# Equivariant graph message-passing layer followed by a top-2 mixture-of-experts layer

A Trainium2 kernel in raw Bass, and a series of changes to it. Each change is traced through the code, then its result is given.

The first block loads 49 tiles of 128 node rows into `X`, prepares index tables for the sorted edges, takes layer-norm statistics with `bn_stats`, and passes each normalised tile through transpose, copy and matmul to write `h_table` and add a first residual to `X`. The second block walks 98 groups of 2048 edges and sums messages into `y_sums`, with a tile-by-tile fallback chosen by `flag`. The later blocks project the sums, normalise again, route each node to two of eight experts and store `X`. Each engine runs its own function in a block; two-deep buffers alternate through `in_pairs`, and counted semaphores order the engines. On the Vector engine, `Chain` attaches an increment to an instruction and waits for it before the next dependent one.

## The inputs

The reference program's inputs, by name, type and shape:

~~~text
x: float32 [6250, 256]
src: int32 [200000]
dst: int32 [200000]
edge_attr_4: float32 [200000, 4]
edge_attr_8: float32 [200000, 8]
node_vec1: float32 [6250, 1]
L0_gnn_W_sc0: float32 [64, 64]
L0_gnn_W_sc1: float32 [64, 64]
L0_gnn_W_lin1_0: float32 [64, 64]
L0_gnn_W_lin1_1: float32 [64, 64]
L0_gnn_fc_w0: float32 [8, 64]
L0_gnn_fc_w1: float32 [64, 256]
L0_gnn_W_lin2_0: float32 [128, 64]
L0_gnn_W_lin2_1: float32 [128, 64]
L0_ffn_router_w: float32 [8, 256]
L0_ffn_w1: float32 [8, 256, 256]
L0_ffn_b1: float32 [8, 256]
L0_ffn_w2: float32 [8, 256, 256]
L0_ffn_b2: float32 [8, 256]
~~~

## The kernel

This version passes the check below. Parts that the changes do not touch are left out, as marked.

~~~python
from contextlib import ExitStack
import numpy as np
import concourse.bass as bass
from concourse import mybir
F32 = mybir.dt.float32
I32 = mybir.dt.int32
U32 = mybir.dt.uint32
ALU = mybir.AluOpType
ACT = mybir.ActivationFunctionType
AX = mybir.AxisListType
P = 128
N, E = 6250, 200000
MUL, NB, RN = 64, 8, 64
D = 4 * MUL
Y = 2 * D
NT = -(-N // P)
NPAD = NT * P
SUBS, QS = 4, 4
WIN = QS * P
GROUP = SUBS * WIN
GT = SUBS * QS
NG = -(-E // GROUP)
EPAD = NG * GROUP
RANKS = P // SUBS
NE, TOPK = 8, 2
CH = 512
EPS = 1e-5
SKIP = 1.0e6
C_S = float(np.float32(np.sin(np.pi / 8.0)))
C_X = float(np.float32(np.cos(np.pi / 8.0)))
INV_M = 1.0 / np.sqrt(MUL)
OUT_SCALE = float(C_X / np.sqrt(2 * MUL) / np.sqrt(16.0) / np.sqrt(RN))
INV_SQRT3 = float(1.0 / np.sqrt(3.0))
def since(eng, sem, value):
    if not isinstance(value, int) or value > 0:
        eng.wait_ge(sem, value)
def in_pairs(eng, count, body):
    body(0, 0, 0)
    body(1, 1, 0)
    with eng.Fori(1, count // 2) as i:
        body(2 * i, 0, i)
        body(2 * i + 1, 1, i)
    if count % 2:
        body(count - 1, 0, count // 2)
class Chain:
    def __init__(self, eng, sem):
        self.eng, self.sem, self.count = eng, sem, 0
    def then(self, ins):
        self.count += 1
        ins.then_inc(self.sem, 1)
        self.eng.wait_ge(self.sem, self.count)
def gnn_moe(nc, x, z, src, dst, dst_nat, firsts, sh, e8, w_sc0, w_sc1, w_l10, w_l11, fc0, fc1, w_l20, w_l21,
            router_t, w1, b1, w2, b2, out):
    h_table = nc.dram_tensor("h_table", (NPAD, D), F32, kind="Internal").ap()
    y_sums = nc.dram_tensor("y_sums", (NPAD, Y), F32, kind="Internal").ap()
    comb_rows = nc.dram_tensor("comb_rows", (NE, NPAD), F32, kind="Internal").ap()
    with ExitStack() as whole:
        def sb(name, shape, dt=F32, ctx=whole):
            return ctx.enter_context(nc.sbuf_tensor(name, shape, dt))
        windows = ExitStack()
        X = sb("X", [P, NT, D])
# ... lines 62 to 74 left out
        flag = sb("flag", [1, 1], I32, windows)
        def stats_to_rstd(dve, st, tmp, chain, sqrt_in, sqrt_out):
            m1, q1, m2, q2 = st[:, :, 1], st[:, :, 2], st[:, :, 4], st[:, :, 5]
            chain.then(dve.tensor_tensor(mean[:, :], m1, m2, ALU.add))
            chain.then(dve.tensor_tensor(tmp[:, :], m1, m2, ALU.subtract))
            chain.then(dve.tensor_scalar(mean[:, :], mean[:, :], 0.5, None, ALU.mult))
            chain.then(dve.scalar_tensor_tensor(tmp[:, :], tmp[:, :], D / 4.0, tmp[:, :], ALU.mult, ALU.mult))
            chain.then(dve.tensor_tensor(tmp[:, :], tmp[:, :], q1, ALU.add))
            dve.tensor_tensor(tmp[:, :], tmp[:, :], q2, ALU.add).then_inc(sqrt_in, 1)
            dve.wait_ge(sqrt_out, 1)
            chain.then(dve.reciprocal(rstd[:, :], rstd[:, :]))
        with ExitStack() as c1:
            def s1(name, shape, dt=F32):
                return sb(name, shape, dt, c1)
            def sem(name):
                return c1.enter_context(nc.semaphore(name))
            CHUNKS, PER = 7, NT // 7
# ... lines 92 to 109 left out
            tps = [c1.enter_context(nc.psum_tensor(f"tps{u}", [P, 512], F32)) for u in range(2)]
            lin_ps, sc_ps = ([c1.enter_context(nc.psum_tensor(f"{name}{u}", [P, 512], F32)) for u in range(2)] for name in ("lin_ps", "sc_ps"))
            base_ps = c1.enter_context(nc.psum_tensor("base_ps", [P, 512], F32))
            col_ps = c1.enter_context(nc.psum_tensor("col_ps", [P, 512], F32))
# ... lines 114 to 116 left out
            pool_step = sem("pool_step")
            dve_step, var_ready, std_ready = sem("dve_step"), sem("var_ready"), sem("std_ready")
            const_ready, z_ready = sem("const_ready"), sem("z_ready")
            xn_ready, tr_ready, xnT_ready, lin_ready = sem("xn_ready"), sem("tr_ready"), sem("xnT_ready"), sem("lin_ready")
            h_ready, x_done = sem("h_ready"), sem("x_done")
            h_out = [sem(f"h_out{u}") for u in range(2)]
            spread_ready, spread_ps, bad_ready = sem("spread_ready"), sem("spread_ps"), sem("bad_ready")
            with nc.Block() as block:
                @block.sync
                def _(sp):
                    sp.dma_start(dst_a[:, :], bass.AP(dst_nat.tensor, 0, [[GROUP, NG], [1, GROUP + 1]])).then_inc(dst_in, 16)
                    sp.dma_start(dst_i[:, :], dst).then_inc(dst_in, 16)
                    sp.dma_start(base_i[0:NG, :, :], firsts).then_inc(dst_in, 16)
                    xt = x.rearrange("(t p) d -> p t d", p=P)
                    for c in range(CHUNKS):
                        sp.dma_start(X[:, c * PER:(c + 1) * PER, :], xt[:, c * PER:(c + 1) * PER, :]).then_inc(x_in[c], 16)
                    def store(t, u, _k):
                        sp.wait_ge(h_ready, t + 1)
                        sp.dma_start(h_table[bass.ds(t * P, P), :], hrow[u][:, :, :].rearrange("p a b -> p (a b)")).then_inc(h_out[u], 16)
                    in_pairs(sp, NT, store)
                    sp.wait_ge(h_out[0], 16 * (NT - NT // 2))
                    sp.wait_ge(h_out[1], 16 * (NT // 2))
                @block.gpsimd
                def _(pool):
                    chain = Chain(pool, pool_step)
                    pool.memset(wlin[:, :, :], 0.0).then_inc(w_zero, 1)
                    chain.then(pool.memset(ident[:, :], 0.0))
                    pool.memset(ones[:, :], 1.0)
                    chain.then(pool.affine_select(out=ident[:, :], in_=ident[:, :], compare_op=ALU.not_equal, fill=1.0,
                                                  base=0, pattern=[[-1, P]], channel_multiplier=1))
                    chain.then(pool.iota(riota[:, :, :], [[0, SUBS], [1, RANKS]], base=0, channel_multiplier=0,
                                         allow_small_or_imprecise_dtypes=True))
                    for j in range(SUBS):
                        chain.then(pool.iota(rcol[j * RANKS:(j + 1) * RANKS, :], [[1, 1]], base=0, channel_multiplier=1,
                                             allow_small_or_imprecise_dtypes=True))
                    pool.sem_inc(pool_const, 1)
                @block.scalar
                def _(act):
                    act.dma_start(zcol[:, :], z).then_inc(z_in, 16)
                    act.wait_ge(w_zero, 1)
                    for b, (top, bottom) in enumerate((((w_l10, w_sc0), (w_l11, w_sc1)), ((w_l11, w_sc1), (w_l11, w_sc1)))):
                        for half, ws in enumerate((top, bottom)):
                            for k, w in enumerate(ws):
                                lo = k * P + half * MUL
                                act.dma_start(wlin[half * MUL:(half + 1) * MUL, b, lo:lo + MUL], w).then_inc(w_in, 16)
                    act.wait_ge(const_ready, 1)
                    act.wait_ge(var_ready, 1)
                    act.activation(rstd[:, :], tmp[:, :], ACT.Sqrt, bias=eps_col[:, 0:1], scale=1.0 / D).then_inc(std_ready, 1)
                    def h_of(t, u, k):
                        act.wait_ge(lin_ready, t + 1)
                        since(act, h_out[u], 16 * k)
                        act.activation(hrow[u][:, :, :], lin_ps[u][:, 0:2 * P].rearrange("p (a b) -> p a b", a=2), ACT.Copy,
                                       scale=z_h[:, bass.ds(t, 1)]).then_inc(h_ready, 1)
                    def body(t, u, k):
                        act.wait_ge(tr_ready, t + 1)
                        since(act, lin_ready, t - 1)
                        act.copy(xnT[u][:, :], tps[u][:, 0:2 * P]).then_inc(xnT_ready, 1)
                        if not isinstance(t, int) or t > 1:
                            h_of(t - 2, u, k - 1)
                    act.wait_ge(z_ready, 2)
                    in_pairs(act, NT, body)
                    h_of(NT - 2, 1, NT // 2 - 1)
                    h_of(NT - 1, 0, NT // 2)
                @block.tensor
                def _(pe):
                    pe.wait_ge(pool_const, 1)
                    pe.wait_ge(spread_ready, 1)
                    pe.matmul(base_ps[:, 0:NG * SUBS], ones[:, :], diag[:, :, :], start=True, stop=True)
                    for k in range(2):
                        pe.matmul(col_ps[:, k * P:k * P + NG], spread[:, k, :, :], ident[:, 0:NG],
                                  start=True, stop=True)
                    pe.wait_ge(bad_ready, 1)
                    pe.matmul(base_ps[0:1, 511:512], bad[:, 2:3], ones[:, 0:1], start=True, stop=True).then_inc(spread_ps, 1)
                    pe.wait_ge(w_in, 16 * 8)
                    def lin(t, u):
                        pe.wait_ge(xnT_ready, t + 1)
                        since(pe, h_ready, t - 1)
                        since(pe, x_done, t - 1)
                        for k, to in enumerate((lin_ps, sc_ps)):
                            for b in range(2):
                                last = pe.matmul(to[u][:, b * P:(b + 1) * P], xnT[u][:, b * P:(b + 1) * P], wlin[:, b, k * P:(k + 1) * P],
                                                 start=True, stop=True)
                        last.then_inc(lin_ready, 1)
                    def body(t, u, k):
                        pe.wait_ge(xn_ready, t + 1)
                        since(pe, xnT_ready, t - 1)
                        for b in range(2):
                            last = pe.transpose(tps[u][:, b * P:(b + 1) * P], xn[u][:, 2 * b:2 * b + 2, :], ident[:, :])
                        last.then_inc(tr_ready, 1)
                        if not isinstance(t, int) or t > 0:
                            lin(t - 1, 1 - u)
                    in_pairs(pe, NT, body)
                    lin(NT - 1, 0)
                @block.vector
                def _(dve):
                    chain = Chain(dve, dve_step)
                    dve.memset(eps_col[:, :], EPS).then_inc(const_ready, 1)
                    dve.wait_ge(z_in, 16)
                    dve.tensor_scalar(z_h[:, :], zcol[:, :], INV_M, None, ALU.mult).then_inc(z_ready, 1)
                    dve.tensor_scalar(z_s[:, :], zcol[:, :], INV_M * C_S, None, ALU.mult).then_inc(z_ready, 1)
                    chain.then(dve.memset(bad[:, :], 0.0))
                    dve.wait_ge(dst_in, 16 * 3)
                    chain.then(dve.memset(base_f[:, :, :], 0.0))
                    chain.then(dve.tensor_copy(base_f[0:NG, :, :], base_i[0:NG, :, :]))
                    chain.then(dve.memset(base_f[0:1, 0, 0:1], 0.0))
                    chain.then(dve.tensor_tensor(diff[:, :], dst_a[:, 1:GROUP + 1], dst_a[:, 0:GROUP], ALU.subtract))
                    chain.then(dve.tensor_reduce(bad[0:NG, 0:1], diff[:, :], AX.X, ALU.min))
                    chain.then(dve.tensor_tensor(diff[:, 0:SUBS], base_f[0:NG, 1, :], base_f[0:NG, 0, :], ALU.subtract))
                    chain.then(dve.tensor_reduce(bad[0:NG, 1:2], diff[:, 0:SUBS], AX.X, ALU.max))
                    chain.then(dve.tensor_scalar(bad[:, 0:1], bad[:, 0:1], 0.0, None, ALU.is_lt))
                    chain.then(dve.tensor_scalar(bad[:, 1:2], bad[:, 1:2], float(RANKS - 1), None, ALU.is_gt))
                    dve.tensor_tensor(bad[:, 2:3], bad[:, 0:1], bad[:, 1:2], ALU.add).then_inc(bad_ready, 1)
                    dve.wait_ge(pool_const, 1)
                    dve.tensor_tensor(diag[:, :, :], ident[:, 0:NG, None].to_broadcast((P, NG, SUBS)),
                                      base_f[:, 0:1, :].to_broadcast((P, NG, SUBS)), ALU.mult)
                    for k in range(2):
                        last = dve.tensor_copy(spread[:, k, :, :], base_f[:, k, :, None].to_broadcast((P, SUBS, RANKS)))
                    last.then_inc(spread_ready, 1)
                    dve.wait_ge(spread_ps, 1)
                    chain.then(dve.tensor_scalar(neg_base[:, :, :].rearrange("p g j -> p (g j)"), base_ps[:, 0:NG * SUBS], -1.0, None, ALU.mult))
                    chain.then(dve.tensor_scalar(ncol[:, :], col_ps[:, 0:NG], rcol[:, 0:1], None, ALU.add))
                    chain.then(dve.tensor_scalar(neg_ncol[:, :], ncol[:, :], -1.0, None, ALU.mult))
                    chain.then(dve.tensor_tensor(next_col[:, :], ncol[:, :], col_ps[:, P:P + NG], ALU.is_ge))
                    chain.then(dve.scalar_tensor_tensor(row_index[:, :], next_col[:, :], SKIP, ncol[:, :], ALU.mult, ALU.add))
                    chain.then(dve.tensor_tensor(rank[:, :].rearrange("p (w q) -> p w q", q=QS), dst_i[:, :].rearrange("p (w q) -> p w q", q=QS),
                                                 neg_base[:, :, :].rearrange("p g j -> p (g j)")[:, :, None].to_broadcast((P, NG * SUBS, QS)), ALU.add))
                    chain.then(dve.tensor_scalar(flag[:, :], base_ps[0:1, 511:512], 0.0, None, ALU.is_gt))
                    for c in range(CHUNKS):
                        dve.wait_ge(x_in[c], 16)
                        for t in range(c * PER, (c + 1) * PER):
                            last = dve.bn_stats(st[:, t, :], X[:, t, :])
                    chain.then(last)
                    stats_to_rstd(dve, st, tmp, chain, var_ready, std_ready)
                    def residual(t, u):
                        dve.wait_ge(lin_ready, t + 1)
                        xt = X[:, bass.ds(t, 1), :].rearrange("p a b -> p (a b)")
                        x0, x1 = xt[:, 0:MUL], xt[:, MUL:D].rearrange("p (v c) -> p c v", c=3)
                        s = sc_ps[u][:, 0:D].rearrange("p (c v) -> p c v", c=4)
                        dve.scalar_tensor_tensor(x0, s[:, 0, :], z_s[:, bass.ds(t, 1)], x0, ALU.mult, ALU.add)
                        dve.scalar_tensor_tensor(x1, s[:, 1:4, :], z_s[:, bass.ds(t, 1)], x1,
                                                 ALU.mult, ALU.add).then_inc(x_done, 1)
                    def body(t, u, k):
                        since(dve, tr_ready, t - 1)
                        xt = X[:, bass.ds(t, 1), :].rearrange("p a b -> p (a b)")
                        m, r = mean[:, bass.ds(t, 1)], rstd[:, bass.ds(t, 1)]
                        dve.tensor_scalar(xn[u][:, 0, :], xt[:, 0:MUL], m, r, ALU.subtract, ALU.mult)
                        dve.tensor_scalar(xn[u][:, 1:4, :], xt[:, MUL:D].rearrange("p (v c) -> p c v", c=3), m, r,
                                          ALU.subtract, ALU.mult).then_inc(xn_ready, 1)
                        if not isinstance(t, int) or t > 1:
                            residual(t - 2, u)
                    in_pairs(dve, NT, body)
                    residual(NT - 2, 1)
                    residual(NT - 1, 0)
        with ExitStack() as c2:
            def s2(name, shape, dt=F32):
                return sb(name, shape, dt, c2)
            def sem(name):
                return c2.enter_context(nc.semaphore(name))
            fc0_s = s2("fc0_s", [P, P])
            fc1_s = s2("fc1_s", [P, 2, D])
            e8_s = [s2(f"e8_s{v}", [P, 2, WIN]) for v in range(2)]
            src_s = [s2(f"src_s{v}", [P, GT], I32) for v in range(2)]
# ... lines 279 to 286 left out
            part = [s2(f"part{v}", [P, Y]) for v in range(2)]
            total = [s2(f"total{v}", [P, Y]) for v in range(2)]
            row_s = [s2(f"row_s{v}", [P, 1], U32) for v in range(2)]
            before = s2("before", [P, P])
            first = s2("first", [P, 2])
            w_ps = [[c2.enter_context(nc.psum_tensor(f"w_ps{k}{h}", [P, 2, D], F32)) for h in range(2)] for k in range(2)]
            y_ps = [c2.enter_context(nc.psum_tensor(f"y_ps{v}", [P, Y], F32)) for v in range(2)]
            hid_ps = c2.enter_context(nc.psum_tensor("hid_ps", [P, WIN], F32))
            t_ps = c2.enter_context(nc.psum_tensor("t_ps", [P, Y], F32))
            pool_went_on, g_went_on = sem("pool_went_on"), sem("g_went_on")
            zero_done, fc_in, fc_zero, before_done = sem("zero_done"), sem("fc_in"), sem("fc_zero"), sem("before_done")
            e8_in = [sem(f"e8_in{v}") for v in range(2)]
            src_in = [sem(f"src_in{v}") for v in range(2)]
            sh_in = [sem(f"sh_in{v}") for v in range(2)]
            xs_in = [[sem(f"xs_in{v}{q}") for q in range(QS)] for v in range(2)]
            hid_done, hid_ready, w_done = sem("hid_done"), sem("hid_ready"), sem("w_done")
            eq_done, sel_done, mid_done, seg_done = sem("eq_done"), sem("sel_done"), sem("mid_done"), sem("seg_done")
            same_done, y_done, part_done, t_done, total_done = sem("same_done"), sem("y_done"), sem("part_done"), sem("t_done"), sem("total_done")
            y_out = [sem(f"y_out{v}") for v in range(2)]
            g_cleared, g_in, g_src, g_gather, g_old, g_put = sem("g_cleared"), sem("g_in"), sem("g_src"), sem("g_gather"), sem("g_old"), sem("g_put")
            g_hid, g_silu, g_w, g_sel, g_row, g_sum, g_new, g_dve, g_zero = (
                sem("g_hid"), sem("g_silu"), sem("g_w"), sem("g_sel"), sem("g_row"), sem("g_sum"), sem("g_new"), sem("g_dve"), sem("g_zero"))
# ... lines 309 to 320 left out
            with nc.Block() as block:
                @block.sync
                def _(sp):
# ... lines 324 to 345 left out
                    with sp.Else():
                        sp.wait_ge(g_zero, 1)
                        with sp.Fori(0, NT) as t:
                            sp.dma_start(y_sums[bass.ds(t * P, P), :], total[0][:, :]).then_inc(g_cleared, 16)
                        sp.wait_ge(g_cleared, 16 * NT)
                        with sp.Fori(0, NG) as g:
                            for j in range(SUBS):
                                for q in range(QS):
                                    s = g * GT + j * QS + q
                                    sp.dma_start(e8_s[0][0:NB, 0, 0:P], e8[bass.ds(g, 1), j // 2, (j % 2) * NB:(j % 2 + 1) * NB, q * P:(q + 1) * P].rearrange("g f e -> (g f) e")).then_inc(g_in, 16)
                                    with nc.allow_non_contiguous_dma(reason="one index a partition"):
                                        sp.dma_start(src_s[0][:, 0:1], src[bass.ds(g, 1), :, j * QS + q:j * QS + q + 1].rearrange("g p t -> (g p) t")).then_inc(g_src, 16)
                                    sp.dma_start(sh_s[0][:, 0, :], sh[bass.ds(g, 1), :, (j * QS + q) * 4:(j * QS + q) * 4 + 4].rearrange("g p t -> (g p) t")).then_inc(g_src, 16)
                                    sp.wait_ge(g_put, 16 * (s + 1))
                                    sp.sem_inc(g_went_on, 1)
                @block.gpsimd
                def _(pool):
                    pool.affine_select(out=before[:, :], in_=ones[:, :], compare_op=ALU.is_gt, fill=0.0,
                                       base=0, pattern=[[-1, P]], channel_multiplier=1).then_inc(before_done, 1)
                    def hold(sem, value):
                        pool.wait_ge(sem, value)
                        pool.sem_inc(pool_went_on, 1)
                    bad = pool.value_load(flag[0:1, 0:1], min_val=0, max_val=1)
                    with pool.If(bad == 0):
                        def scatter(g, v):
                            hold(total_done, 2 * (g + 1))
                            pool.indirect_dma_start(y_sums, bass.IndirectOffsetOnAxis(ap=row_s[v][:, 0:1], axis=0), total[v][:, :], None,
                                                    bounds_check=NPAD - 1, oob_is_err=False).then_inc(y_out[v], 16)
# ... lines 374 to 393 left out
                    with pool.Else():
                        with pool.Fori(0, NG * GT) as s:
# ... lines 396 to 403 left out
                            pool.indirect_dma_start(y_sums, bass.IndirectOffsetOnAxis(ap=row_s[1][:, 0:1], axis=0), total[0][:, :], None,
                                                    bounds_check=NPAD - 1, oob_is_err=False).then_inc(g_put, 16)
                        pool.wait_ge(g_put, 16 * NG * GT)
                @block.scalar
                def _(act):
# ... lines 409 to 423 left out
                        def body(g, v, k, last=False):
                            started = not isinstance(g, int) or g > 0
                            if started:
                                take_part(g - 1, 1 - v)
                            if not last:
                                silu(g + 1, 1 - v, 0)
                            if started:
                                take_total(g - 1, 1 - v, k - 1 + v)
                            if not last:
                                silu(g + 1, 1 - v, 1)
# ... lines 434 to 449 left out
                def _(pe):
                    pe.wait_ge(fc_in, 16 * 4)
                    bad = pe.value_load(flag[0:1, 0:1], min_val=0, max_val=1)
                    with pe.If(bad == 0):
                        def first_layer(g, v, k, h):
                            pe.wait_ge(e8_in[v], 16 * (k + 1))
                            since(pe, hid_ready, 2 * g + h)
                            pe.matmul(hid_ps[:, :], fc0_s[:, :], e8_s[v][:, h, :], start=True, stop=True).then_inc(hid_done, 1)
                        def second_layer(g, v, q):
                            if q == 0:
# ... lines 460 to 475 left out
                        def hand_over(g, v):
                            since(pe, part_done, g)
                            since(pe, same_done, g)
                            pe.matmul(y_ps[v][0:RANKS, :], carry[1 - v][:, :], part[1 - v][:, :], start=False, stop=True,
                                      skip_group_check=True).then_inc(y_done, 1)
                        def merge(g, v):
                            pe.wait_ge(part_done, g + 1)
                            pe.wait_ge(same_done, g + 1)
                            since(pe, total_done, 2 * g)
                            pe.matmul(t_ps[:, :], same[v][:, :, :], part[v][:, :], start=True, stop=True).then_inc(t_done, 1)
                        def body(g, v, k, last=False):
                            started = not isinstance(g, int) or g > 0
                            for q in range(QS):
                                second_layer(g, v, q)
                                if q > 0:
                                    sum_up(g, v, q - 1)
                                elif started:
                                    sum_up(g - 1, 1 - v, QS - 1)
                                    hand_over(g - 1, 1 - v)
                                if q == 2 and started:
                                    merge(g - 1, 1 - v)
                                if q % 2 and not last:
                                    first_layer(g + 1, 1 - v, k + v, q // 2)
# ... lines 499 to 511 left out
                    with pe.Else():
                        with pe.Fori(0, NG * GT) as s:
                            pe.wait_ge(g_in, 16 * (s + 1))
                            pe.matmul(hid_ps[:, 0:P], fc0_s[:, :], e8_s[0][:, 0, 0:P], start=True, stop=True).then_inc(g_hid, 1)
                            pe.wait_ge(g_silu, s + 1)
                            pe.matmul(w_ps[0][0][:, :, :], hid[0][0][:, 0:P], fc1_s[:, :, :], start=True, stop=True).then_inc(g_w, 1)
                            pe.wait_ge(g_sel, 3 * s + 1)
                            pe.transpose(t_ps[:, 0:P], same[0][:, :, :], ident[:, :]).then_inc(g_sum, 1)
                            pe.wait_ge(g_sel, 3 * s + 3)
                            parts = list(segment(pe, y_ps[0][:, :], lambda c: sel[0][:, c, :, :].rearrange("p a r -> p (a r)"), mid[0][:, 0, :], True))
# ... lines 522 to 525 left out
                def _(dve):
# ... lines 527 to 536 left out
                    with dve.If(bad == 0):
                        def select(g, v, k):
# ... lines 539 to 543 left out
                            dve.tensor_tensor(sel[v][:, :, :, :], eq[:, :, None, :].to_broadcast((P, GT, 4, RANKS)),
                                              sh_s[v][:, :, :, None].to_broadcast((P, GT, 4, RANKS)), ALU.mult).then_inc(sel_done, 1)
                        def share(g, v, last):
                            since(dve, t_done, g - 1)
# ... lines 548 to 551 left out
                            dve.scalar_tensor_tensor(same[v][:, :, :], riota[:, :, :], neg_ncol[:, bass.ds(g, 1)],
                                                     neg_base[:, bass.ds(g, 1), :].rearrange("p g j -> p (g j)")[:, :, None].to_broadcast((P, SUBS, RANKS)),
                                                     ALU.add, ALU.is_equal).then_inc(same_done, 1)
                        def messages(g, v, k, q):
                            dve.wait_ge(w_done, 4 * g + q + 1)
# ... lines 557 to 561 left out
                        def body(g, v, k, last=False):
                            select(g, v, k)
                            for q in range(QS):
                                messages(g, v, k, q)
                                if q == 1:
                                    share(g, v, last)
# ... lines 568 to 574 left out
                    with dve.Else():
                        with dve.Fori(0, NG * GT) as s:
                            def step(n, ins):
                                ins.then_inc(g_dve, 1)
                                dve.wait_ge(g_dve, s * 4 + n)
                            dst_col = rank[:, bass.ds(s, 1)]
                            dve.wait_ge(g_src, 32 * (s + 1))
                            step(1, dve.tensor_scalar(dst_col, dst_i[:, bass.ds(s, 1)], 1.0, None, ALU.mult))
                            dve.tensor_scalar(same[0][:, :, :].rearrange("p j r -> p (j r)"), dst_col.to_broadcast((P, P)), 1.0, None, ALU.mult).then_inc(g_sel, 1)
                            dve.tensor_scalar(row_s[0][:, :], dst_col, 1.0, None, ALU.mult).then_inc(g_row, 1)
                            dve.wait_ge(g_sum, 2 * s + 1)
                            eqm = eq[:, 0:4, :].rearrange("p a b -> p (a b)")
# ... lines 587 to 599 left out
                            dve.wait_ge(g_old, 16 * (s + 1))
                            dve.tensor_tensor(total[0][:, :], total[1][:, :], y_ps[0][:, :], ALU.add).then_inc(g_new, 1)
        windows.close()
        with ExitStack() as c3:
            def s3(name, shape, dt=F32):
                return sb(name, shape, dt, c3)
            def sem(name):
                return c3.enter_context(nc.semaphore(name))
# ... lines 608 to 622 left out
            with nc.Block() as block, ExitStack() as c:
# ... lines 624 to 633 left out
                tps = [c.enter_context(nc.psum_tensor(f"ytp{u}", [P, Y], F32)) for u in range(2)]
                ops = [c.enter_context(nc.psum_tensor(f"yop{u}", [P, 512], F32)) for u in range(2)]
                logit_ps = c.enter_context(nc.psum_tensor("logit_ps", [P, 512], F32))
                ct_ps = c.enter_context(nc.psum_tensor("ct_ps", [P, 512], F32))
                LW = -(-NT // 16)
                @block.sync
                def _(sp):
                    def load(t, u, k):
                        since(sp, tr_done, t - 1)
                        sp.dma_start(yb[u][:, :], y_sums[bass.ds(t * P, P), :]).then_inc(x_in[u], 16)
                    in_pairs(sp, NT, load)
                    for e in range(NE):
                        sp.dma_start(w1_s[:, e, :, :], w1[e].rearrange("(k p) n -> p k n", p=P)).then_inc(w_in, 16)
                        sp.dma_start(w2_s[:, e, :, :], w2[e].rearrange("(k p) n -> p k n", p=P)).then_inc(w_in, 16)
                    sp.dma_start(b1_s[:, :, :], b1).then_inc(w_in, 16)
                    sp.wait_ge(b2_zero, 1)
                    sp.dma_start(b2_s[0:NE, :], b2).then_inc(w_in, 16)
                    sp.wait_ge(combT_done, 1)
                    for b in range(LW):
                        tiles = min(16, NT - 16 * b)
                        sp.dma_start(comb_rows.rearrange("e (t p) -> t e p", p=P)[16 * b:16 * b + tiles, :, :], combT[0:tiles * NE, b, :]).then_inc(comb_out, 16)
                    sp.wait_ge(comb_out, 16 * LW)
                    sp.wait_ge(w_in, 16 * (2 * NE + 2))
                @block.gpsimd
                def _(pool):
                    pool.iota(eighth[:, :], [[-1, NE]], base=NE, channel_multiplier=0, allow_small_or_imprecise_dtypes=True).then_inc(pool_ready, 1)
                    def body(t, u, k):
                        pool.wait_ge(tn_done, t + 1)
                        xt = X[:, bass.ds(t, 1), :].rearrange("p a b -> p (a b)")
                        pool.tensor_tensor(xt, xt, tn[u][:, :], ALU.add)
                        pool.wait_ge(tp_taken, t + 1)
                        pool.tensor_copy(tT[:, :, bass.ds(t * P, P)], tnT[u][:, :, :]).then_inc(kept, 1)
                    in_pairs(pool, NT, body)
                @block.scalar
                def _(act):
                    act.dma_start(wl2[:, 0, :], w_l20).then_inc(wl_in, 16)
                    for h in range(2):
                        act.dma_start(wl2[(1 - h) * MUL:(2 - h) * MUL, 1, :], w_l21[h * MUL:(h + 1) * MUL, :]).then_inc(wl_in, 16)
                    act.dma_start(router_s[:, :, :], router_t.rearrange("(k p) e -> p k e", p=P)).then_inc(wl_in, 16)
                    act.wait_ge(wl_in, 64)
                    act.mul(wl2[0:MUL, 0, :], wl2[0:MUL, 0, :], OUT_SCALE)
                    act.mul(wl2[MUL:P, 0, :], wl2[MUL:P, 0, :], OUT_SCALE * INV_SQRT3)
                    act.mul(wl2[:, 1, :], wl2[:, 1, :], OUT_SCALE).then_inc(wl_ready, 1)
                    def take(t, u, k):
                        act.wait_ge(tr_done, t + 1)
                        since(act, o_done, t - 1)
                        act.copy(yT[u][:, :], tps[u][:, :]).then_inc(tr_taken, 1)
                    in_pairs(act, NT, take)
                    act.wait_ge(var_ready, 1)
                    act.activation(rstd[:, :], tmp[:, :], ACT.Sqrt, bias=eps_col[:, 0:1], scale=1.0 / D).then_inc(std_ready, 1)
                    def keep(t, u, k):
                        act.wait_ge(tp_done, t + 1)
                        since(act, kept, t - 1)
                        since(act, logit_done, t - 1)
                        act.copy(tnT[u][:, :, :], ops[u][:, 0:D].rearrange("p (k n) -> p k n", k=2)).then_inc(tp_taken, 1)
                    in_pairs(act, NT, keep)
                    act.wait_ge(shifted, 1)
                    act.activation(prob[:, :, :], rest[:, :, :], ACT.Exp).then_inc(powered, 1)
                    act.wait_ge(combT_ps, 1)
                    act.copy(combT[:, :, :], ct_ps[:, 0:LW * P].rearrange("p (b n) -> p b n", b=LW)).then_inc(combT_done, 1)
                @block.tensor
                def _(pe):
# ... lines 696 to 703 left out
                    def turn(t, u, k):
                        pe.wait_ge(x_in[u], 16 * (k + 1))
                        since(pe, tr_taken, t - 1)
                        for b in range(4):
# ... lines 708 to 736 left out
                def _(dve):
                    chain = Chain(dve, dve_step)
                    dve.memset(b2_s[:, :], 0.0).then_inc(b2_zero, 1)
                    dve.memset(ct_ps[:, :], 0.0)
                    def residual(t, u, k):
                        dve.wait_ge(o_done, t + 1)
                        xt = X[:, bass.ds(t, 1), :].rearrange("p a b -> p (a b)")
                        dve.scalar_tensor_tensor(xt, ops[u][:, 0:D], zcol[:, bass.ds(t, 1)], xt, ALU.mult, ALU.add).then_inc(o_taken, 1)
                        if not isinstance(t, int) or t > 0:
                            stats(t - 1)
                    def stats(t):
                        dve.wait_ge(o_taken, t + 1)
                        dve.bn_stats(st[:, bass.ds(t, 1), :].rearrange("p a b -> p (a b)"), X[:, bass.ds(t, 1), :].rearrange("p a b -> p (a b)"))
# ... lines 750 to 753 left out
                    def norm(t, u, k):
                        since(dve, tp_done, t - 1)
                        since(dve, kept, t - 1)
                        xt = X[:, bass.ds(t, 1), :].rearrange("p a b -> p (a b)")
                        dve.tensor_scalar(tn[u][:, :], xt, mean[:, bass.ds(t, 1)], rstd[:, bass.ds(t, 1)], ALU.subtract, ALU.mult).then_inc(tn_done, 1)
                    in_pairs(dve, NT, norm)
                    def wide(col):
                        return col[:, :, None].to_broadcast((P, NT, NE))
# ... lines 762 to 764 left out
                    chain.then(dve.tensor_reduce(top[0][:, :], logit, AX.X, ALU.max))
                    dve.tensor_tensor(rest[:, :, :], logit, wide(top[0]), ALU.subtract).then_inc(shifted, 1)
                    dve.wait_ge(powered, 1)
                    chain.then(dve.tensor_reduce(top[0][:, :], prob[:, :, :], AX.X, ALU.add))
# ... lines 769 to 786 left out
                    chain.then(dve.tensor_tensor(pick[0][:, :, :], pick[0][:, :, :], prob[:, :, :], ALU.mult))
                    dve.tensor_tensor(comb[:, :, :], pick[0][:, :, :], wide(top[2]), ALU.mult).then_inc(comb_done, 1)
            with nc.Block() as block, ExitStack() as c:
                cbc = [sb(f"cbc{u}", [P, NE, CH], F32, c) for u in range(2)]
# ... lines 791 to 794 left out
                hps = [c.enter_context(nc.psum_tensor(f"hps{m}", [P, CH], F32)) for m in range(4)]
                acc = [c.enter_context(nc.psum_tensor(f"acc{d}", [P, CH], F32)) for d in range(2)]
                fps = [c.enter_context(nc.psum_tensor(f"fps{n}", [P, 2, D], F32)) for n in range(2)]
                def esem(name):
                    return c.enter_context(nc.semaphore(name))
# ... lines 800 to 803 left out
                FULL = NPAD // CH
                LASTW = NPAD - FULL * CH
                U = 2 * NE
                def chunks(eng, body):
                    in_pairs(eng, FULL, lambda n, u, k: body(n, u, k, CH))
                    body(FULL, FULL % 2, FULL // 2, LASTW)
                @block.sync
                def _(sp):
                    sp.wait_ge(crow_zero, 1)
                    def load(n, u, k, w):
                        since(sp, e_done, U * (n - 1))
                        sp.dma_start(crow[u][0:NE, 0:w], comb_rows[:, bass.ds(n * CH, w)]).then_inc(c_in[u], 16)
                        sp.dma_start(cbc[u][:, :, 0:w], comb_rows[:, bass.ds(n * CH, w)][None, :, :].to_broadcast((P, NE, w))).then_inc(c_in[u], 16)
                    chunks(sp, load)
                @block.gpsimd
                def _(pool):
                    def store(n, u, k, w):
                        pool.wait_ge(x_done, n + 1)
                        pool.dma_start(out.rearrange("(t p) d -> p t d", p=P)[:, bass.ds(n * (CH // P), w // P), :],
                                       X[:, bass.ds(n * (CH // P), w // P), :]).then_inc(out_in, 16)
                    chunks(pool, store)
                    pool.wait_ge(out_in, 16 * (FULL + 1))
                @block.scalar
                def _(act):
                    def body(n, u, k, w):
                        for e in range(NE):
                            for m in range(2):
                                i = U * n + 2 * e + m
                                s = (2 * e + m) % 4
                                act.wait_ge(h_done, i + 1)
                                since(act, gs_done, i - 3)
                                act.activation(g_s[s][:, 0:w], hps[s][:, 0:w], ACT.Gelu, bias=b1_s[:, e, m:m + 1]).then_inc(g_done, 1)
                            if e == 1 and (not isinstance(n, int) or n > 0):
                                take(n - 1, CH)
                    def take(n, w):
                        act.wait_ge(e_done, U * (n + 1))
                        since(act, f_done, n)
                        for d in range(2):
                            last = act.copy(oT[:, d, 0:w], acc[d][:, 0:w])
                        last.then_inc(oT_done, 1)
                    chunks(act, body)
                    take(FULL, LASTW)
# ... lines 846 to 876 left out
                    def body(n, u, k, w):
                        started = not isinstance(n, int) or n > 0
                        for e in range(NE):
                            up(n, u, k, w, e)
                            if e >= 2:
                                down(n, u, k, w, e - 2)
                            if e == 4 and started:
                                finish(n - 1, CH)
                        for e in (NE - 2, NE - 1):
                            down(n, u, k, w, e)
# ... lines 887 to 889 left out
                def _(dve):
                    for u in range(2):
                        last = dve.memset(crow[u][:, :], 0.0)
                    last.then_inc(crow_zero, 1)
                    def body(n, u, k, w):
                        dve.wait_ge(c_in[u], 32 * (k + 1))
                        for e in range(NE):
                            for m in range(2):
                                i = U * n + 2 * e + m
                                s = (2 * e + m) % 4
                                dve.wait_ge(g_done, i + 1)
                                since(dve, e_done, i - 3)
                                dve.tensor_tensor(gs[s][:, 0:w], g_s[s][:, 0:w], cbc[u][:, e, 0:w], ALU.mult).then_inc(gs_done, 1)
                            if e == 4 and (not isinstance(n, int) or n > 0):
                                add(n - 1, CH)
                    def add(n, w):
                        dve.wait_ge(f_done, n + 1)
                        for h in range(-(-w // (2 * P))):
                            tiles = min(2, w // P - 2 * h)
                            xt = X[:, bass.ds(n * (CH // P) + 2 * h, tiles), :]
                            last = dve.tensor_tensor(xt, fps[h][:, 0:tiles, :], xt, ALU.add)
                        last.then_inc(x_done, 1)
                    chunks(dve, body)
                    add(FULL, LASTW)
def kernel(x, src, dst, edge_attr_4, edge_attr_8, node_vec1, L0_gnn_W_sc0, L0_gnn_W_sc1, L0_gnn_W_lin1_0,
# ... lines 915 to 923 left out
    def by_tile(a):
        a = a.reshape((NG, SUBS, P, QS) + a.shape[1:])
        return np.moveaxis(a, 2, 1)
# ... lines 927 to 946 left out
    aps = {k: nc.dram_tensor(f"in_{k}", a.shape, mybir.dt.from_np(a.dtype), kind="ExternalInput").ap() for k, a in arrays.items()}
    out = nc.dram_tensor("out_0", (NPAD, D), F32, kind="ExternalOutput").ap()
# ... lines 949 to 952 left out
~~~

## The check

Each version is built for the chip and then run in the instruction-level simulator with its race detector on. The run must end, and the outputs must be finite and agree with the reference within bounds. A version can fail by a data race (a PSUM bank conflict among them), a semaphore race, a deadlock, NaN or inf, wrong values, a read of memory that it has not written, or a refusal by the build. The simulator fills memory that was never written with NaN and refuses most reads of bytes that still belong to an earlier tile.

## Change 1, to the kernel above

~~~diff
--- before.py
+++ after.py
@@ -244,8 +244,7 @@
                     for c in range(CHUNKS):
                         dve.wait_ge(x_in[c], 16)
                         for t in range(c * PER, (c + 1) * PER):
-                            last = dve.bn_stats(st[:, t, :], X[:, t, :])
-                    chain.then(last)
+                            dve.bn_stats(st[:, t, :], X[:, t, :])
                     stats_to_rstd(dve, st, tmp, chain, var_ready, std_ready)
                     def residual(t, u):
                         dve.wait_ge(lin_ready, t + 1)
~~~

The change drops the `chain.then(last)` that followed the `bn_stats` loop, so `stats_to_rstd` comes straight after the last `bn_stats`. Two things are to be checked: whether every `bn_stats` write of `st` is complete before the first `tensor_tensor` of `stats_to_rstd` reads it, and whether the counts that `Chain` awaits on `dve_step` still match the increments made.

`dve.bn_stats(st[:, t, :], X[:, t, :])` runs 49 times, in seven chunks of seven, and none of the 49 now carries an increment. The last wait on the Vector engine's own work before the loop follows the write of `flag`, at 17 on `dve_step`; the waits inside the loop name `x_in[c]` and concern loads only. Then `dve.tensor_tensor(mean[:, :], m1, m2, ALU.add)` reads `st[:, :, 1]` and `st[:, :, 4]` over all 49 tiles, and its own wait comes after it. So every write of `st`, from the first `bn_stats` on, has no wait on it before that read. The Trainium skill, page "VectorE: DVE Perf Modes", states that the drain between two operations does not make a same-engine read-after-write safe.

`Chain.then` raises `self.count` and attaches one increment together. Dropping one call lowers both by one, so the addition into `mean` becomes step 18 instead of 19 and the counts on `dve_step` still agree. The missing order on `st` remains: its read races with its writes.

Verdict: it fails with a data race.

Result: the version failed with a data race.

~~~text
RaceCondition: Single-core race (core 0)
READ(st) without proper synchronization with prior op WRITE(st) which is DVE instruction #25, but this READ is only synchronized with DVE instructions through #24.
Prior Instruction I-319 : DVE BNStats wait:S[x_in0]>=16 out=[dt.float32@st_set:[[294, 128], [1, 6]]] in=[dt.float32@X_set:[[12544, 128], [1, 256]]] 
Current Instruction I-374 : DVE TensorTensor out=[dt.float32@mean_set:[[49, 128], [1, 49]]] in=[dt.float32@st_set+1:[[294, 128], [6, 49]], dt.float32@st_set+4:[[294, 128], [6, 49]]] op=AluOpType.add  update:S[dve_step]++1
~~~

## Change 2, to the kernel above

~~~diff
--- before.py
+++ after.py
@@ -352,12 +352,11 @@
                             for j in range(SUBS):
                                 for q in range(QS):
                                     s = g * GT + j * QS + q
+                                    sp.wait_ge(g_put, 16 * s)
                                     sp.dma_start(e8_s[0][0:NB, 0, 0:P], e8[bass.ds(g, 1), j // 2, (j % 2) * NB:(j % 2 + 1) * NB, q * P:(q + 1) * P].rearrange("g f e -> (g f) e")).then_inc(g_in, 16)
                                     with nc.allow_non_contiguous_dma(reason="one index a partition"):
                                         sp.dma_start(src_s[0][:, 0:1], src[bass.ds(g, 1), :, j * QS + q:j * QS + q + 1].rearrange("g p t -> (g p) t")).then_inc(g_src, 16)
                                     sp.dma_start(sh_s[0][:, 0, :], sh[bass.ds(g, 1), :, (j * QS + q) * 4:(j * QS + q) * 4 + 4].rearrange("g p t -> (g p) t")).then_inc(g_src, 16)
-                                    sp.wait_ge(g_put, 16 * (s + 1))
-                                    sp.sem_inc(g_went_on, 1)
                 @block.gpsimd
                 def _(pool):
                     pool.affine_select(out=before[:, :], in_=ones[:, :], compare_op=ALU.is_gt, fill=0.0,
~~~

In the fallback loop the sync engine now waits for `g_put` at `16 * s` before its loads instead of `16 * (s + 1)` after them, and no longer increments `g_went_on`. Two things are to be checked: whether all reads of `e8_s[0]`, `src_s[0]` and `sh_s[0]` for one step precede the next step's loads, and whether no wait depends on `g_went_on`.

With `GT` at 16 and `j * QS + q` running 0 to 15, `s` counts 0 to 1567 without a gap. On the sync queue the sequence was loads of step 0, wait for 16, loads of step 1, wait for 32. It is now wait for 0, loads of step 0, wait for 16, loads of step 1. The wait for 0 is met at once. Between the loads of step `s` and those of step `s + 1` stands the same `g_put` value, `16 * (s + 1)`, so reads that preceded the next overwrite of `e8_s[0]`, `src_s[0]` and `sh_s[0]` still do. The sync queue loses its final wait for 25088, but `pool.wait_ge(g_put, 16 * NG * GT)` waits for that very value.

The removed `sp.sem_inc(g_went_on, 1)` followed the sync engine's own `g_put` wait and recorded that wait only. No printed line waits on `g_went_on`, and the loop's hand-offs use other names: `pe.wait_ge(g_in, 16 * (s + 1))` and `dve.wait_ge(g_src, 32 * (s + 1))` take the loads, and `g_put` returns the buffers. Those three counts are unchanged.

Verdict: it passes the check.

Result: the version passed the check.

## Change 3, to the kernel above

~~~diff
--- before.py
+++ after.py
@@ -207,6 +207,13 @@
                             lin(t - 1, 1 - u)
                     in_pairs(pe, NT, body)
                     lin(NT - 1, 0)
+                    pe.wait_ge(spread_ready, 1)
+                    pe.matmul(base_ps[:, 0:NG * SUBS], ones[:, :], diag[:, :, :], start=True, stop=True)
+                    for k in range(2):
+                        pe.matmul(col_ps[:, k * P:k * P + NG], spread[:, k, :, :], ident[:, 0:NG],
+                                  start=True, stop=True)
+                    pe.wait_ge(bad_ready, 1)
+                    pe.matmul(base_ps[0:1, 511:512], bad[:, 2:3], ones[:, 0:1], start=True, stop=True).then_inc(spread_ps, 1)
                 @block.vector
                 def _(dve):
                     chain = Chain(dve, dve_step)
~~~

The change repeats the index matmuls into `base_ps` and `col_ps` at the end of the tensor engine's first block, while the earlier ones stay. Two things are to be checked: whether the Vector engine's reads of `base_ps` and `col_ps` are ordered before the second writes, and whether every wait on `spread_ps` keeps its meaning with a second increment.

The Vector engine reads `base_ps` and `col_ps` in the writes of `neg_base`, `ncol`, `next_col` and `flag`. Each goes through `chain.then`, so all four are complete before the first `bn_stats`, and every increment of `xn_ready` comes later still. On the tensor engine the repeat stands after `lin(NT - 1, 0)`. Before that, tile 48 has passed `pe.wait_ge(xn_ready, t + 1)` at 49, and the Vector engine makes the 49th increment long after its read for `flag`. The second writes are therefore ordered behind every one of those reads. They take the same `diag`, `spread`, `bad`, `ones` and `ident`, with `spread_ready` and `bad_ready` already at 1, and `start=True` overwrites instead of adding.

`spread_ps` goes from 1 to 2. Its wait is `dve.wait_ge(spread_ps, 1)`, placed before the write of `neg_base`. The first index matmuls meet it, and the second increment sits behind the same `xn_ready` count of 49, hence behind that wait. The wait can only have been met by the first set of matmuls, so its meaning holds.

Verdict: it passes the check.

Result: the version passed the check.

## Change 4, on top of change 2

~~~diff
--- before.py
+++ after.py
@@ -124,9 +124,6 @@
             with nc.Block() as block:
                 @block.sync
                 def _(sp):
-                    sp.dma_start(dst_a[:, :], bass.AP(dst_nat.tensor, 0, [[GROUP, NG], [1, GROUP + 1]])).then_inc(dst_in, 16)
-                    sp.dma_start(dst_i[:, :], dst).then_inc(dst_in, 16)
-                    sp.dma_start(base_i[0:NG, :, :], firsts).then_inc(dst_in, 16)
                     xt = x.rearrange("(t p) d -> p t d", p=P)
                     for c in range(CHUNKS):
                         sp.dma_start(X[:, c * PER:(c + 1) * PER, :], xt[:, c * PER:(c + 1) * PER, :]).then_inc(x_in[c], 16)
@@ -159,6 +156,9 @@
                             for k, w in enumerate(ws):
                                 lo = k * P + half * MUL
                                 act.dma_start(wlin[half * MUL:(half + 1) * MUL, b, lo:lo + MUL], w).then_inc(w_in, 16)
+                    act.dma_start(dst_a[:, :], bass.AP(dst_nat.tensor, 0, [[GROUP, NG], [1, GROUP + 1]])).then_inc(dst_in, 16)
+                    act.dma_start(dst_i[:, :], dst).then_inc(dst_in, 16)
+                    act.dma_start(base_i[0:NG, :, :], firsts).then_inc(dst_in, 16)
                     act.wait_ge(const_ready, 1)
                     act.wait_ge(var_ready, 1)
                     act.activation(rstd[:, :], tmp[:, :], ACT.Sqrt, bias=eps_col[:, 0:1], scale=1.0 / D).then_inc(std_ready, 1)
@@ -171,22 +171,14 @@
                         act.wait_ge(tr_ready, t + 1)
                         since(act, lin_ready, t - 1)
                         act.copy(xnT[u][:, :], tps[u][:, 0:2 * P]).then_inc(xnT_ready, 1)
-                        if not isinstance(t, int) or t > 1:
-                            h_of(t - 2, u, k - 1)
+                        if not isinstance(t, int) or t > 0:
+                            h_of(t - 1, 1 - u, k - 1 + u)
                     act.wait_ge(z_ready, 2)
                     in_pairs(act, NT, body)
-                    h_of(NT - 2, 1, NT // 2 - 1)
                     h_of(NT - 1, 0, NT // 2)
                 @block.tensor
                 def _(pe):
                     pe.wait_ge(pool_const, 1)
-                    pe.wait_ge(spread_ready, 1)
-                    pe.matmul(base_ps[:, 0:NG * SUBS], ones[:, :], diag[:, :, :], start=True, stop=True)
-                    for k in range(2):
-                        pe.matmul(col_ps[:, k * P:k * P + NG], spread[:, k, :, :], ident[:, 0:NG],
-                                  start=True, stop=True)
-                    pe.wait_ge(bad_ready, 1)
-                    pe.matmul(base_ps[0:1, 511:512], bad[:, 2:3], ones[:, 0:1], start=True, stop=True).then_inc(spread_ps, 1)
                     pe.wait_ge(w_in, 16 * 8)
                     def lin(t, u):
                         pe.wait_ge(xnT_ready, t + 1)
@@ -207,6 +199,13 @@
                             lin(t - 1, 1 - u)
                     in_pairs(pe, NT, body)
                     lin(NT - 1, 0)
+                    pe.wait_ge(spread_ready, 1)
+                    pe.matmul(base_ps[:, 0:NG * SUBS], ones[:, :], diag[:, :, :], start=True, stop=True)
+                    for k in range(2):
+                        pe.matmul(col_ps[:, k * P:k * P + NG], spread[:, k, :, :], ident[:, 0:NG],
+                                  start=True, stop=True)
+                    pe.wait_ge(bad_ready, 1)
+                    pe.matmul(base_ps[0:1, 511:512], bad[:, 2:3], ones[:, 0:1], start=True, stop=True).then_inc(spread_ps, 1)
                 @block.vector
                 def _(dve):
                     chain = Chain(dve, dve_step)
@@ -214,7 +213,32 @@
                     dve.wait_ge(z_in, 16)
                     dve.tensor_scalar(z_h[:, :], zcol[:, :], INV_M, None, ALU.mult).then_inc(z_ready, 1)
                     dve.tensor_scalar(z_s[:, :], zcol[:, :], INV_M * C_S, None, ALU.mult).then_inc(z_ready, 1)
+                    for c in range(CHUNKS):
+                        dve.wait_ge(x_in[c], 16)
+                        with dve.Fori(c * PER, (c + 1) * PER) as t:
+                            dve.bn_stats(st[:, bass.ds(t, 1), :].rearrange("p a b -> p (a b)"),
+                                         X[:, bass.ds(t, 1), :].rearrange("p a b -> p (a b)"))
                     chain.then(dve.memset(bad[:, :], 0.0))
+                    stats_to_rstd(dve, st, tmp, chain, var_ready, std_ready)
+                    def residual(t, u):
+                        dve.wait_ge(lin_ready, t + 1)
+                        xt = X[:, bass.ds(t, 1), :].rearrange("p a b -> p (a b)")
+                        x0, x1 = xt[:, 0:MUL], xt[:, MUL:D].rearrange("p (v c) -> p c v", c=3)
+                        s = sc_ps[u][:, 0:D].rearrange("p (c v) -> p c v", c=4)
+                        dve.scalar_tensor_tensor(x0, s[:, 0, :], z_s[:, bass.ds(t, 1)], x0, ALU.mult, ALU.add)
+                        dve.scalar_tensor_tensor(x1, s[:, 1:4, :], z_s[:, bass.ds(t, 1)], x1,
+                                                 ALU.mult, ALU.add).then_inc(x_done, 1)
+                    def body(t, u, k):
+                        since(dve, tr_ready, t - 1)
+                        xt = X[:, bass.ds(t, 1), :].rearrange("p a b -> p (a b)")
+                        m, r = mean[:, bass.ds(t, 1)], rstd[:, bass.ds(t, 1)]
+                        dve.tensor_scalar(xn[u][:, 0, :], xt[:, 0:MUL], m, r, ALU.subtract, ALU.mult)
+                        dve.tensor_scalar(xn[u][:, 1:4, :], xt[:, MUL:D].rearrange("p (v c) -> p c v", c=3), m, r,
+                                          ALU.subtract, ALU.mult).then_inc(xn_ready, 1)
+                        if not isinstance(t, int) or t > 0:
+                            residual(t - 1, 1 - u)
+                    in_pairs(dve, NT, body)
+                    residual(NT - 1, 0)
                     dve.wait_ge(dst_in, 16 * 3)
                     chain.then(dve.memset(base_f[:, :, :], 0.0))
                     chain.then(dve.tensor_copy(base_f[0:NG, :, :], base_i[0:NG, :, :]))
@@ -293,7 +317,7 @@
             y_ps = [c2.enter_context(nc.psum_tensor(f"y_ps{v}", [P, Y], F32)) for v in range(2)]
             hid_ps = c2.enter_context(nc.psum_tensor("hid_ps", [P, WIN], F32))
             t_ps = c2.enter_context(nc.psum_tensor("t_ps", [P, Y], F32))
-            pool_went_on, g_went_on = sem("pool_went_on"), sem("g_went_on")
+            pool_went_on = sem("pool_went_on")
             zero_done, fc_in, fc_zero, before_done = sem("zero_done"), sem("fc_in"), sem("fc_zero"), sem("before_done")
             e8_in = [sem(f"e8_in{v}") for v in range(2)]
             src_in = [sem(f"src_in{v}") for v in range(2)]
~~~

The change moves index preparation behind normalisation, its loads to the scalar queue, adds a passage with `bn_stats` in `Fori` loops and a `residual` lag of one tile, shortens the `h_of` lag to one tile, and drops `g_went_on`. Two things are to be checked: whether the wait after the memset of `bad` covers every `bn_stats` write of `st`, and whether the one-tile waits on `lin_ready` form no cycle.

In the inserted passage 49 `bn_stats` precede `chain.then(dve.memset(bad[:, :], 0.0))`. The Trainium skill, page "TensorE: Matmul & The Clock Gate", calls the Vector queue strict FIFO, so the wait on that memset covers `st`. `residual(t - 1, 1 - u)` needs `lin_ready` at `t`; `lin(t - 1)` needs `xn_ready` at `t + 1`, raised just before, and `xnT_ready` at `t`, which follows earlier transposes. Those waits form no cycle.

The diff adds a passage, yet the version it starts from keeps its own after `flag`. When that second one starts, `tr_ready` and `lin_ready` are already 49. Its tile 0 writes `xn[0]`; tile 2 writes `xn[0]` again after `since(dve, tr_ready, t - 1)`, which asks for 1 and passes on the old count. In the first passage that wait implied that the tensor engine had seen tile 0's `xn_ready`; here nothing orders the two writes of `xn[0]`.

The second residual would also spoil `X`, but `residual(0, u)` comes only after that write of tile 2.

Verdict: it fails with a data race.

Result: the version failed with a data race.

~~~text
RaceCondition: Single-core race (core 0)
WRITE(xn0) without proper synchronization with prior op WRITE(xn0) which is DVE instruction #333, but this WRITE is only synchronized with DVE instructions through #332.
Prior Instruction I-644 : DVE TensorScalarPtr wait:S[dve_step]>=30 out=[dt.float32@xn0_set:[[256, 128], [1, 64]]] in=[dt.float32@X_set:[[12544, 128], [1, 64]], dt.float32@mean_set:[[49, 128], [1, 1]], dt.float32@rstd_set:[[49, 128], [1, 1]]] op0=AluOpType.subtract reverse0=False op1=AluOpType.mult reverse1=False apply_transpose=False is_tensor_scalar_addr=False is_scalar_tensor_tensor=False is_tensor_tensor_scan=False negate_second_output=False 
[cut]
~~~
